# Cross-attention with ReLU features, then a top-2 expert feed-forward layer

A Trainium2 kernel in raw Bass, and a series of changes to it. Each change is traced through the code, then its result is given.

Each engine runs its own program, and the programs meet only through semaphores that count finished instructions and transfers. A first pass sums key-value products per batch, a second normalizes queries and forms the attention output, and a third projects it, adds bias and residual, normalizes again and computes router logits; sixteen tiles of 128 rows flow through mostly two-slot buffers with fixed lags between stages. Expert weights are loaded from the first pass on, scaled by a power of two and split into two FP16 halves, all but the last two units of them during the second and third passes. After the top-2 choice, tokens are given slots, gathered from DRAM by indirect DMA, sent through the experts and added to the output. Matmul results land in eight PSUM banks, which are refilled only after waits on the engines that read them.

## The inputs

The reference program's inputs, by name, type and shape:

~~~text
x: float32 [4, 512, 256]
ctx_1024: float32 [4, 512, 256]
mask_BxS2_ff1: float32 [4, 512]
L0_xattn_wq: float32 [256, 256]
L0_xattn_wk: float32 [256, 256]
L0_xattn_wv: float32 [256, 256]
L0_xattn_ln_gamma: float32 [256]
L0_xattn_ln_beta: float32 [256]
L0_xattn_dense_w: float32 [256, 256]
L0_xattn_dense_b: float32 [256]
L0_ffn_gate_w: float32 [8, 256]
L0_ffn_w1: float32 [8, 1024, 256]
L0_ffn_w2: float32 [8, 256, 1024]
~~~

## The kernel

This version passes the check below. Parts that the changes do not touch are left out, as marked.

~~~python
from contextlib import ExitStack
import concourse.bass as bass
import numpy as np
from concourse import mybir
F32 = mybir.dt.float32
F16 = mybir.dt.float16
BF16 = mybir.dt.bfloat16
I32 = mybir.dt.int32
U32 = mybir.dt.uint32
ALU = mybir.AluOpType
ACT = mybir.ActivationFunctionType
AX = mybir.AxisListType
P = 128
B, S, D = 4, 512, 256
N = B * S
DC = D // P
H, DH = 16, 16
HPC = P // DH
E, F, TOPK = 8, 1024, 2
FC = F // P
NT = N // P
NH = S // H
NLT = P // NH
TPB = S // P
ST = N * TOPK // P + E - 1
UNIT = D * F // P
VA = P + 2
KVW = P + HPC
NORM1, NORM2 = 2.0 ** 11, 2.0 ** 15
GATE_UP = 2.0 ** 12
PAD = N
EPS_IN, EPS_LN, EPS_K = 1e-5, 1e-6, 1e-6
CONSTS = {}
# ... lines 34 to 39 left out
CW = _at
# ... lines 41 to 43 left out
    def put(name, value):
        a, b = CONSTS[name]
        c[:, a:b] = value
# ... lines 47 to 61 left out
def build(nc, xq, xr, ctxT, maskT, wq, wkv, wd, gamma, beta, gbT, bd, gw, w1, w2, consts, out):
    x2_rows = nc.dram_tensor("x2_rows", [N + P, 2 * D], F16).ap()
    with ExitStack() as stack:
        def sb(name, shape, dt=F32):
            return stack.enter_context(nc.sbuf_tensor(name, shape, dt))
        def sem(name):
            return stack.enter_context(nc.semaphore(name))
        bank = [stack.enter_context(nc.psum_tensor(f"bank{i}", [P, 512], F32)) for i in range(8)]
# ... lines 70 to 79 left out
        vgamma_sb, vbeta_sb = vgb_sb[:, 0], vgb_sb[:, 1]
        w_sq = sb("w_sq", [P, 2 * E])
        w_root = sb("w_root", [P, 2 * E])
        w_scale = sb("w_scale", [P, 2 * E])
        unscale = sb("unscale", [P, E])
        bd_sb = sb("bd_sb", [1, D])
        bd_parts = sb("bd_parts", [1, 3, D], BF16)
        bias_rows = sb("bias_rows", [3, D], BF16)
        ones16 = sb("ones16", [3, P], BF16)
        c_sb = sb("c_sb", [P, CW])
        def const(name):
            a, b = CONSTS[name]
            return c_sb[:, a:b]
        ident = const("ident")
        x_sb = sb("x_sb", [P, NT, D])
# ... lines 95 to 114 left out
        def place(k):
            return w_sb[:, k + 1:k + 3].rearrange("p a (t d) -> p (a t) d", d=D)
# ... lines 117 to 124 left out
        z_sb = sb("z_sb", [P, 2, H])
        stat = {k: sb(f"stat_{k}", [P, 2, 6]) for k in "qor"}
        mv = {k: sb(f"mv_{k}", [P, 2, 2]) for k in "qor"}
        std = {k: sb(f"std_{k}", [P, 2, 1]) for k in "qor"}
        rs = {k: sb(f"rs_{k}", [P, 2, 1]) for k in "qor"}
        nmr = {k: sb(f"nmr_{k}", [P, 2, 1]) for k in "qor"}
        top_v = sb("top_v", [P, 2, 8])
        top_i = sb("top_i", [P, 2, 8], U32)
        carved = [0]
        def carve(*shape):
            size = int(np.prod(shape))
            a = carved[0]
            carved[0] += size
            names = "abc"[:len(shape)]
            spread = " ".join(names)
            return work1[:, a:a + size].rearrange(f"p ({spread}) -> p {spread}", **dict(zip(names, shape)))
# ... lines 141 to 171 left out
        slot_scale = carve(ST)
        def lent(a, n, dt=F16):
            return x_sb[:, a:a + 2 * n].rearrange("p (u n) d -> p u (n d)", u=2).bitcast(dt)
        hT_sb, xg_sb, gT_sb, y_sb = lent(0, 2), lent(8, 1), lent(10, 1), lent(12, 1, F32)
# ... lines 176 to 178 left out
        zero_sb = sb("zero_sb", [P, D])
        kv_ps, kvacc_ps = bank[0:4], bank[4:6]
        xT_ps, q_ps, qT_ps, att_ps = bank[6], (bank[7], bank[2]), bank[0], bank[1]
        aT_ps, o_ps, x2T_ps, lg_ps = bank[4], (bank[5], bank[1]), bank[2], bank[3]
        within_ps, total_ps, slots_ps = bank[6], bank[7], bank[0]
        h_ps, hT_ps, gT_ps, y_ps = bank[0:2], bank[2:4], bank[4][:, :].bitcast(F16), bank[5:7]
        total_sq = {(0, E): bank[3], (E, 2 * E - 2): bank[6], (2 * E - 2, 2 * E): bank[3]}
        consts_in, wkv_in, ctx_in, x_in = sem("consts_in"), sem("wkv_in"), [sem(f"ctx_in{i}") for i in range(4)], sem("x_in")
        small_in, late_in = sem("small_in"), sem("late_in")
        w1_in, w2_in = [sem(f"w1_in{i}") for i in range(2)], [sem(f"w2_in{i}") for i in range(E)]
        sq_done, sqsum_done, root_done, pow_done, clamp_done, inv_done, scale_done = (
            sem(n) for n in ("sq_done", "sqsum_done", "root_done", "pow_done", "clamp_done", "inv_done", "scale_done"))
        scaled_done = sem("scaled_done")
# ... lines 192 to 206 left out
            sem(n) for n in ("qTps_done", "qpT_done", "attps_done", "den_done", "z_done", "att_done"))
        head_done = sem("head_done")
        aTps_done, aT_done, o_done, on_done, ogamma_done, og_done = (
            sem(n) for n in ("aTps_done", "aT_done", "o_done", "on_done", "ogamma_done", "og_done"))
        x1_done, x2_done, x2Tps_done, x2T_done, lgps_done = (
            sem(n) for n in ("x1_done", "x2_done", "x2Tps_done", "x2T_done", "lgps_done"))
        bias_step, bias_in, ones16_done = sem("bias_step"), sem("bias_in"), sem("ones16_done")
        x2hi_done, x2lo_done = sem("x2hi_done"), sem("x2lo_done")
        x1_stored, x2_stored = ([sem(f"{n}{i}") for i in range(2)] for n in ("x1_stored", "x2_stored"))
        topv_done, topi_done, choicev_done, choicei_done = (
            sem(n) for n in ("topv_done", "topi_done", "choicev_done", "choicei_done"))
        stat_done = {k: sem(f"stat_done_{k}") for k in "qor"}
        mv_done = {k: sem(f"mv_done_{k}") for k in "qor"}
        std_done = {k: sem(f"std_done_{k}") for k in "qor"}
        rs_done = {k: sem(f"rs_done_{k}") for k in "qor"}
        nmr_done = {k: sem(f"nmr_done_{k}") for k in "qor"}
        slot_step, chosen_done, within_done, total_done, gdiff_done, gexp_done = (
# ... lines 224 to 234 left out
        SMALL, LATE = 3, 5
        def wait(eng, s, count):
            if not isinstance(count, int) or count > 0:
                eng.wait_ge(s, count)
        def plain(eng, *needs):
            eng.wait_ge(consts_in, 16)
            for s, count in needs:
                wait(eng, s, count)
        def live(t, n):
            return not isinstance(t, int) or 0 <= t < n
        def col(t):
            return bass.DynSlice(t, 1)
        def behind(t, u, k):
            return t - k, (u - k) % TPB
        def batch_of(t, u):
            return t // TPB if isinstance(t, int) else (t - u) // TPB
        def unit(k):
            return w_sb[:, col(k + 1)].rearrange("p a n -> p (a n)")
        def split(k):
            both = w_sb[:, col(k)].rearrange("p a n -> p (a n)").bitcast(F16)
            return both[:, 0:UNIT], both[:, UNIT:2 * UNIT]
        HALF = UNIT // 2
        CONV2, CONV3 = 3, 9
        SQ3 = CONV3 - 2
        SPLIT = 2 * (2 * E - 2)
        def pass1(eng, step):
            for t in range(TPB):
                step(t, t)
            with eng.Fori(1, B) as b:
                for u in range(TPB):
                    step(b * TPB + u, u)
            for t in range(NT, NT + 4):
                step(t, t % TPB)
        def pass23(eng, step, lag):
            first = lag + 2
            for t in range(first):
                step(t, t % 2)
            with eng.Fori(first // 2, NT // 2) as i:
                for u in range(2):
                    step(i * 2 + u, u)
            for t in range(NT, NT + lag):
                step(t, t % 2)
# ... lines 277 to 286 left out
        def _(sp):
# ... lines 288 to 296 left out
            with sp.Fori(1, B) as b:
                for u in range(TPB):
                    t = b * TPB + u
                    sp.wait_ge(kv_done, t - (TPB - 1))
                    sp.dma_start(ctx_sb[:, u], ctxT[:, col(t)].rearrange("p a c n -> p (a c) n")).then_inc(ctx_in[u], 16)
                sp.wait_ge(xq_in, b * 16)
                here = bass.DynSlice(b * TPB, TPB)
                sp.dma_start(xq_sb[:, here], xq[:, here]).then_inc(xq_in, 16)
            for dst, src in ((wq_sb[:, :, :], wq), (gbT_sb[:, :, :], gbT), (wd_sb[:, :, :], wd), (gw_sb[:, :, :], gw),
                             (bd_sb[:, :], bd)):
                sp.dma_start(dst, src).then_inc(late_in, 16)
            sp.wait_ge(zero_done, 1)
            sp.dma_start(x2_rows[N:N + P, :], zero_sb[:, :].bitcast(F16)).then_inc(zero_stored, 16)
# ... lines 310 to 312 left out
            def spread(b):
                sp.wait_ge(att_done, (b + 1) * TPB)
                for i in range(NLT):
                    sp.dma_start(heads_sb[b * NH:(b + 1) * NH, i::NLT, :],
                                 att_sb[i * NH:(i + 1) * NH, b * TPB:(b + 1) * TPB]).then_inc(spread_in[b], 16)
            for e in (0, 1):
                sp.dma_start(unit(E + e), w2[:, e]).then_inc(w2_in[e], 16)
            sp.wait_ge(bias_step, 5)
            for i in range(3):
                sp.dma_start(bias_rows[i:i + 1, :], bd_parts[:, i]).then_inc(bias_in, 16)
            for b in range(B):
                if b == B - 1:
                    sp.wait_ge(xTps_done, NT)
                    for e in (2, 3):
                        sp.dma_start(unit(E + e), w2[:, e]).then_inc(w2_in[e], 16)
                spread(b)
            for b in range(B):
                sp.wait_ge(spread_in[b], 16 * NLT)
            for e in (4, 5):
                sp.dma_start(unit(E + e), w2[:, e]).then_inc(w2_in[e], 16)
            def step(t, u):
                s, us = t - 4, u
                if live(s, NT):
                    wait(sp, x1_done, s + 1)
                    sp.dma_start(out[bass.DynSlice(s * P, P), :], x1_sb[:, us]).then_inc(x1_stored[us], 16)
                s, us = t - 7, (u - 7) % 2
                if live(s, NT):
                    wait(sp, x2lo_done, s + 1)
                    sp.dma_start(x2_rows[bass.DynSlice(s * P, P), :], x2p_sb[:, us]).then_inc(x2_stored[us], 16)
                if isinstance(t, int) and t == NT + 1:
                    sp.wait_ge(head_done, NT)
                    for e in (6, 7):
                        sp.dma_start(unit(E + e), w2[:, e]).then_inc(w2_in[e], 16)
            pass23(sp, step, LAG3)
        @block.tensor
        def _(pe):
            def transpose(dst, src, chunks, done, eye=ident):
                for c in range(chunks):
                    last = nc.tensor.transpose(dst[:, c * P:(c + 1) * P], src[:, c * P:(c + 1) * P], eye)
                last.then_inc(done, 1)
            def add_squares(a, b):
                pe.wait_ge(sq_done, b + 1)
                nc.tensor.matmul(total_sq[a, b][:, 0:b - a], const("ones"), w_sq[:, a:b],
                                 start=True, stop=True).then_inc(sqsum_done, 1)
            pe.wait_ge(wkv_in, 16)
            def step1(t, u):
                if live(t, NT):
                    wait(pe, ctx_in[u], 16 * ((t - u) // TPB + 1) if isinstance(t, int) else (t - u) * (16 // TPB) + 16)
                    wait(pe, vn_done, t - (TPB - 1))
                    for c in range(DC):
# ... lines 363 to 377 left out
            pe.wait_ge(consts_in, 16)
            pe.wait_ge(late_in, 16 * LATE)
            def step2(t, u):
                s, us = t - 4, u
                if live(s, NT):
                    wait(pe, qn_done, s + 1)
                    wait(pe, relu_q, s * DC)
                    transpose(qT_ps, qn_sb[:, us], DC, qTps_done)
                s, us = t - 1, (u - 1) % 2
                if live(s, NT):
                    if isinstance(s, int) and s == 1:
                        pe.wait_ge(vn_done, NT)
                    wait(pe, xT_done, s + 1)
                    wait(pe, qn_done, s - 1)
                    for c in range(DC):
                        last = nc.tensor.matmul(q_ps[us][:, 0:D], xT_sb[:, us, c * P:(c + 1) * P], wq_sb[:, c, :],
                                                start=(c == 0), stop=(c == DC - 1))
                    last.then_inc(q_done, 1)
                s, us = t - 5, (u - 5) % 2
                if live(s, NT):
                    b = s // TPB
                    wait(pe, kvbd_done, (b + 1) * DC)
                    wait(pe, kvsum_done, (b + 1) * DC)
                    wait(pe, qpT_done, s + 1)
                    wait(pe, att_done, s)
                    batch = kvbd[:, col(b)].rearrange("p a c n -> p (a c) n")
                    for c in range(DC):
                        last = nc.tensor.matmul(att_ps[:, c * KVW:(c + 1) * KVW], qpT_sb[:, us, c * P:(c + 1) * P],
                                                batch[:, c, :], start=True, stop=True)
                    last.then_inc(attps_done, 1)
                if live(t, NT):
                    wait(pe, xn_done, t + 1)
                    wait(pe, xT_done, t)
                    transpose(xT_ps, xn_sb[:, u], DC, xTps_done)
                if isinstance(t, int) and t == CONV2 - 1:
                    add_squares(0, E)
            pass23(pe, step2, LAG2)
            pe.wait_ge(kvbd_done, DC * B)
            pe.wait_ge(ones16_done, 1)
            pe.wait_ge(bias_in, 16 * 3)
            def step3(t, u):
                s, us = t - 6, u
                if live(s, NT):
                    wait(pe, x2_done, s + 1)
                    wait(pe, x2T_done, s)
                    transpose(x2T_ps, x2_sb[:, us], DC, x2Tps_done)
                if live(t, NT):
                    wait(pe, head_done, t + 1)
                    wait(pe, aT_done, t)
                    transpose(aT_ps, head_sb[:, u], DC, aTps_done)
                s, us = t - 7, (u - 7) % 2
                if live(s, NT):
                    wait(pe, x2T_done, s + 1)
                    wait(pe, topi_done, s)
                    for c in range(DC):
                        last = nc.tensor.matmul(lg_ps[:, 0:E], x2T_sb[:, us, c * P:(c + 1) * P], gw_sb[:, c, :],
                                                start=(c == 0), stop=(c == DC - 1))
                    last.then_inc(lgps_done, 1)
                s, us = t - 1, (u - 1) % 2
                if live(s, NT):
                    wait(pe, aT_done, s + 1)
                    wait(pe, on_done, s - 1)
                    for c in range(DC):
                        nc.tensor.matmul(o_ps[us][:, 0:D], aT_sb[:, us, c * P:(c + 1) * P], wd_sb[:, c, :],
                                         start=(c == 0), stop=False)
                    nc.tensor.matmul(o_ps[us][:, 0:D], ones16[:, :], bias_rows[:, :],
                                     start=False, stop=True).then_inc(o_done, 1)
                if isinstance(t, int) and t == CONV3 - 1:
                    add_squares(E, 2 * E - 2)
            pass23(pe, step3, LAG3)
            pe.wait_ge(chosen_done, 1)
            flat = chosen[:, :, :].rearrange("p t e -> p (t e)")
            nc.tensor.matmul(within_ps[:, 0:NT * E], const("tri"), flat, start=True, stop=True).then_inc(within_done, 1)
            nc.tensor.matmul(total_ps[:, 0:NT * E], const("ones"), flat, start=True, stop=True).then_inc(total_done, 1)
            add_squares(2 * E - 2, 2 * E)
            for k in range(TOPK * NT):
# ... lines 454 to 460 left out
            pe.wait_ge(ident16_done, 1)
            pe.wait_ge(wlo_done, 2 * E)
            def rows_T(j, par):
                wait(pe, gathered[par], (j - par) * 8 + 16)
                wait(pe, gT_done, j)
                transpose(gT_ps, xg_sb[:, par], 2 * DC, gTps_done, ident16[:, :])
            def expert(j, layer):
                e = pe.value_load(exp_i[0:1, col(j)], min_val=0, max_val=E - 1)
                return split(layer * E + e)
# ... lines 470 to 506 left out
            layer1(0, 0)
            pe.wait_ge(wlo_done, SPLIT + 2)
            pass4(pe, step4)
        @block.scalar
        def _(act):
            def norm(dst, src, r, m, done):
                nc.scalar.activation(dst, src, ACT.Identity, bias=m, scale=r).then_inc(done, 1)
            def root(k, s, us, eps):
                wait(act, mv_done[k], s + 1)
                nc.scalar.activation(std[k][:, us], mv[k][:, us, 1:2], ACT.Sqrt, bias=const(eps)).then_inc(std_done[k], 1)
            def sum_squares(k, before, need, count, dst=squares):
                plain(act, (need, count), (sq_done, before))
                nc.scalar.activation(dst, unit(k), ACT.Square, accum_out=w_sq[:, col(k)]).then_inc(sq_done, 1)
            def roots(a, b, parts):
                act.wait_ge(sqsum_done, parts)
                nc.scalar.activation(w_root[:, a:b], total_sq[a, b][:, 0:b - a], ACT.Sqrt).then_inc(root_done, 1)
            def leading(k, half, count, scaled=False):
                a, b = half * HALF, (half + 1) * HALF
                if scaled:
                    plain(act, (scaled_done, (count + 1) // 2))
                    nc.scalar.copy(split(k)[0][:, a:b], unit(k)[:, a:b]).then_inc(whi_done, 1)
                else:
                    plain(act, (wlo_done, count - half))
                    nc.scalar.activation(split(k)[0][:, a:b], unit(k)[:, a:b], ACT.Copy,
                                         scale=w_scale[:, col(k)]).then_inc(whi_done, 1)
            act.wait_ge(consts_in, 16)
            def step1(t, u):
                par = u % 2
                if live(t, NT):
# ... lines 536 to 538 left out
                    nc.scalar.activation(kv_std[:, par], kv_mv[:, par, :, 1], ACT.Sqrt,
                                         bias=const("eps_ln")).then_inc(kvstd_done, 1)
                s, us = t - 1, (u - 1) % TPB
                par = us % 2
# ... lines 543 to 559 left out
                if live(t, NT):
                    a, b = u % 2 * HALF, (u % 2 + 1) * HALF
                    act.dma_start(unit(e)[:, a:b], w1[:, col(e)].rearrange("p a n -> p (a n)")[:, a:b]).then_inc(w1_in[odd], 16)
            pass1(act, step1)
            act.wait_ge(late_in, 16 * LATE)
            act.wait_ge(xmvcopy_done, B)
            nc.scalar.activation(x_std[:, :], x_mv[:, :, 1], ACT.Sqrt, bias=const("eps_in")).then_inc(xstd_done, 1)
            def step2(t, u):
                s, us = t - 1, (u - 1) % 2
                if live(s, NT):
                    wait(act, xTps_done, s + 1)
                    nc.scalar.copy(xT_sb[:, us], xT_ps[:, 0:D]).then_inc(xT_done, 1)
                s, us = t - 3, (u - 3) % 2
                if live(s, NT):
                    wait(act, nmr_done["q"], s + 1)
                    norm(qn_sb[:, us], q_ps[us][:, 0:D], rs["q"][:, us], nmr["q"][:, us], qn_done)
                s, us = t - 4, u
                if live(s, NT):
                    wait(act, qTps_done, s + 1)
                    wait(act, qpT_done, s - 1)
                    for c in range(DC):
                        nc.scalar.activation(qr_sb[:, us, c * P:(c + 1) * P], qT_ps[:, c * P:(c + 1) * P], ACT.Relu,
                                             bias=gbT_sb[:, 1, c:c + 1], scale=gbT_sb[:, 0, c:c + 1]).then_inc(relu_q, 1)
                s, us = t - 2, u
                if live(s, NT):
                    root("q", s, us, "eps_ln")
                if isinstance(t, int) and t == CONV2 - 1:
                    sum_squares(E - 1, E, w1_in[1], 16 * E, w_sb[:, 0])
                    roots(0, E, 1)
                if isinstance(t, int) and t == CONV2:
                    act.wait_ge(scale_done, 1)
                i, half = t - CONV2, (u - CONV2) % 2
                if live(i, 2 * E):
                    leading((i - half) // 2, half, i, scaled=half == 1)
            pass23(act, step2, LAG2)
            act.wait_ge(wlo_done, 2 * E)
            for e in range(4):
                sum_squares(E + e, E + e + 1, w2_in[e], 16, w_sb[:, E])
            def step3(t, u):
                s, us = t - 1, (u - 1) % 2
                if live(s, NT):
                    wait(act, aTps_done, s + 1)
                    nc.scalar.copy(aT_sb[:, us], aT_ps[:, 0:D]).then_inc(aT_done, 1)
                s, us = t - 3, (u - 3) % 2
                if live(s, NT):
                    wait(act, nmr_done["o"], s + 1)
                    norm(on_sb[:, us], o_ps[us][:, 0:D], rs["o"][:, us], nmr["o"][:, us], on_done)
                s, us = t - 6, u
                if live(s, NT):
                    wait(act, x2_done, s + 1)
                    wait(act, x2_stored[us], (s - us) * 8)
                    nc.scalar.copy(x2p_sb[:, us, 0:D], x2_sb[:, us]).then_inc(x2hi_done, 1)
                    wait(act, x2Tps_done, s + 1)
                    wait(act, lgps_done, s - 1)
                    nc.scalar.copy(x2T_sb[:, us], x2T_ps[:, 0:D]).then_inc(x2T_done, 1)
                s, us = t - 2, u
                if live(s, NT):
                    root("o", s, us, "eps_ln")
                s, us = t - 4, u
                if live(s, NT):
                    root("r", s, us, "eps_in")
                if isinstance(t, int) and SQ3 <= t < CONV3:
                    e = 4 + t - SQ3
                    sum_squares(E + e, E + e + 1, w2_in[e], 16)
                if isinstance(t, int) and t == CONV3 - 1:
                    roots(E, 2 * E - 2, 2)
                    act.wait_ge(scale_done, 2)
                i, half = t - CONV3, (u - CONV3) % 2
                if live(i, 2 * E - 4):
                    leading(E + (i - half) // 2, half, 2 * E + i)
            pass23(act, step3, LAG3)
            act.wait_ge(gdiff_done, 1)
            nc.scalar.activation(gdiff[:, 1], gdiff[:, 0], ACT.Exp).then_inc(gexp_done, 1)
            act.wait_ge(wlo_done, SPLIT)
            for e in (E - 2, E - 1):
                sum_squares(E + e, E + e + 1, w2_in[e], 16, w_sb[:, 2 * E - 2])
            roots(2 * E - 2, 2 * E, 3)
            act.wait_ge(scale_done, 3)
            for i, k in enumerate((2 * E - 2, 2 * E - 1)):
                nc.scalar.activation(unit(k), unit(k), ACT.Copy, scale=w_scale[:, k:k + 1]).then_inc(scaled_done, 1)
                act.wait_ge(scaled_done, E + i + 1)
                act.wait_ge(wlo_done, SPLIT + i)
                nc.scalar.copy(split(k)[0], unit(k)).then_inc(whi_done, 1)
            act.wait_ge(slots_done, 1)
# ... lines 644 to 657 left out
            def gated(j, par):
                wait(act, yps_done, j + 1)
                wait(act, added, (j - 1) * 16)
                nc.scalar.mul(y_sb[:, par], y_ps[par][:, 0:D], slot_gate[:, col(j)]).then_inc(y_done, 1)
            pass4(act, step4)
            gated(ST - 1, (ST - 1) % 2)
        @block.gpsimd
        def _(pool):
            nc.gpsimd.memset(zero_sb[:, :], 0.0).then_inc(zero_done, 1)
            pool.wait_ge(small_in, 16 * SMALL)
            def step1(t, u):
                s, us = t - 1, (u - 1) % 2
                if live(s, NT):
                    wait(pool, kn_done, s + 1)
                    wait(pool, kp_done, s - 1)
                    nc.gpsimd.tensor_tensor(k_g[:, us], k_n[:, us], gamma_sb[:, :], ALU.mult).then_inc(kvgamma_done, 1)
                    wait(pool, kvgamma_done, s + 1)
                    nc.gpsimd.tensor_tensor(k_g[:, us], k_g[:, us], beta_sb[:, :], ALU.add).then_inc(kvbeta_done, 1)
            pass1(pool, step1)
            nc.gpsimd.memset(ones16[:, :], 1.0).then_inc(ones16_done, 1)
            pool.wait_ge(late_in, 16 * LATE)
            for i in range(3):
                pool.wait_ge(bias_step, 2 * i)
                nc.gpsimd.tensor_copy(bd_parts[:, i], bd_sb[:, :]).then_inc(bias_step, 1)
                if i < 2:
                    pool.wait_ge(bias_step, 2 * i + 1)
                    nc.gpsimd.tensor_tensor(bd_sb[:, :], bd_sb[:, :], bd_parts[:, i], ALU.subtract).then_inc(bias_step, 1)
            pool.wait_ge(x_in, 16)
            def step2(t, u):
                if live(t, NT):
                    row = x_sb[:, col(t)].rearrange("p a d -> p (a d)")
                    nc.gpsimd.tensor_tensor(row, row, beta_sb[:, :], ALU.add).then_inc(xb_done, 1)
                i, half = t - CONV2 + 1, (u - CONV2 + 1) % 2
                if isinstance(i, int) and i == 0:
                    pool.wait_ge(scale_done, 1)
                if half == 0 and live(i, 2 * E):
                    raw = unit(i // 2)[:, HALF:]
                    nc.gpsimd.tensor_tensor(raw, raw, w_scale[:, col(i // 2)].to_broadcast([P, HALF]), ALU.mult).then_inc(scaled_done, 1)
                i, half = t - CONV2 - 1, (u - CONV2 - 1) % 2
                if half == 1 and live(i, 2 * E):
                    k = (i - half) // 2
                    plain(pool, (whi_done, i + 1))
                    hi, lo = split(k)
                    nc.gpsimd.tensor_tensor(lo[:, HALF:], unit(k)[:, HALF:], hi[:, HALF:], ALU.subtract).then_inc(wlo_done, 1)
            pass23(pool, step2, LAG2)
            for b in range(B):
                pool.wait_ge(spread_in[b], 16 * NLT)
            def step3(t, u):
                if live(t, NT):
                    wait(pool, aTps_done, t - 1)
                    nc.gpsimd.tensor_copy(head_sb[:, u].rearrange("p (n e) -> p n e", e=DH),
                                          heads_sb[:, :, bass.DynSlice(t * DH, DH)]).then_inc(head_done, 1)
                s, us = t - 3, (u - 3) % 2
                if live(s, NT):
                    wait(pool, on_done, s + 1)
                    nc.gpsimd.tensor_tensor(on_sb[:, us], on_sb[:, us], gamma_sb[:, :], ALU.mult).then_inc(og_done, 1)
                s, us = t - 6, u
                if live(s, NT):
                    wait(pool, x2hi_done, s + 1)
                    nc.gpsimd.tensor_tensor(x2p_sb[:, us, D:], x2_sb[:, us], x2p_sb[:, us, 0:D], ALU.subtract).then_inc(x2lo_done, 1)
            pass23(pool, step3, LAG3)
            for i, k in enumerate((2 * E - 2, 2 * E - 1)):
                pool.wait_ge(whi_done, SPLIT + i + 1)
                hi, lo = split(k)
                nc.gpsimd.tensor_tensor(lo, unit(k), hi, ALU.subtract).then_inc(wlo_done, 1)
            pool.wait_ge(slot_done, 1)
            for par in range(2):
# ... lines 725 to 727 left out
            def gather(j, par, copied, before):
                nc.gpsimd.tensor_copy(grow_sb[:, par], slot_row[:, col(j)]).then_inc(copied, 1)
                plain(pool, (copied, before))
                nc.gpsimd.indirect_dma_start(
                    out=xg_sb[:, par], out_offset=None, in_=x2_rows,
                    in_offset=bass.IndirectOffsetOnAxis(ap=grow_sb[:, par], axis=0)).then_inc(gathered[par], 16)
            def step4(j, par):
                if live(j + 3, ST):
# ... lines 736 to 738 left out
                wait(pool, added, j * 16)
                nc.gpsimd.tensor_copy(row_sb[:, par], slot_row[:, col(j)]).then_inc(row_done, 1)
                plain(pool, (row_done, j + 1), (y_done, j + 1))
                nc.gpsimd.indirect_dma_start(
# ... lines 743 to 752 left out
        def _(dve):
            def stats(k, s, us, src):
                nc.vector.bn_stats(stat[k][:, us], src).then_inc(stat_done[k], 1)
                plain(dve, (stat_done[k], s + 1))
                nc.vector.bn_aggr(mv[k][:, us], stat[k][:, us]).then_inc(mv_done[k], 1)
            def inverse(k, s, us, used):
                wait(dve, std_done[k], s + 1)
                if used is not None:
                    wait(dve, used, s - 1)
                nc.vector.reciprocal(rs[k][:, us], std[k][:, us]).then_inc(rs_done[k], 1)
            def shift(k, s, us):
                wait(dve, rs_done[k], s + 1)
                nc.vector.scalar_tensor_tensor(nmr[k][:, us], mv[k][:, us, 0:1], -1.0, rs[k][:, us],
                                               ALU.mult, ALU.mult).then_inc(nmr_done[k], 1)
            def scales(a, b, parts, norm):
                bits = w_root[:, a:b].bitcast(I32)
                dve.wait_ge(root_done, parts)
                nc.vector.tensor_scalar(bits, bits, 0x7F800000, None, ALU.bitwise_and).then_inc(pow_done, 1)
                dve.wait_ge(pow_done, parts)
                nc.vector.tensor_scalar(w_root[:, a:b], w_root[:, a:b], 2.0 ** -60, None, ALU.max).then_inc(clamp_done, 1)
                dve.wait_ge(clamp_done, parts)
                nc.vector.reciprocal(w_scale[:, a:b], w_root[:, a:b]).then_inc(inv_done, 1)
                dve.wait_ge(inv_done, parts)
                nc.vector.tensor_scalar(w_scale[:, a:b], w_scale[:, a:b], norm / 2, None, ALU.mult).then_inc(scale_done, 1)
            def rest(k, a, b, count):
                wait(dve, whi_done, count + 1)
                hi, lo = split(k)
                nc.vector.scalar_tensor_tensor(lo[:, a:b], unit(k)[:, a:b], w_scale[:, col(k)], hi[:, a:b],
                                               ALU.mult, ALU.subtract).then_inc(wlo_done, 1)
# ... lines 782 to 791 left out
            def step1(t, u):
# ... lines 793 to 812 left out
                if live(s, NT):
                    wait(dve, kvbeta_done, s + 1)
                    wait(dve, acc_done, s - 1)
                    nc.vector.tensor_scalar(kp_sb[:, us], k_g[:, us], 0.0, EPS_K, ALU.max, ALU.add).then_inc(kp_done, 1)
                if live(r, NT):
                    wait(dve, kvnmr_done, r + 1)
# ... lines 819 to 821 left out
                if live(q, NT):
                    if uq == 0:
                        wait(dve, xq_in, 16 * (q // TPB) + 16)
                    if uq == 0:
                        wait(dve, xmvcopy_done, q // TPB)
                    nc.vector.bn_stats(x_stat[:, uq % 2], xq_sb[:, col(q)].rearrange("p a d -> p (a d)")).then_inc(xstat_done, 1)
                if live(s, NT):
                    nc.vector.tensor_copy(va_sb[:, us, :, P:VA], masks_sb[:, col(s)].to_broadcast([P, DC, 2])).then_inc(vmask_done, 1)
                if live(q, NT):
                    plain(dve, (xstat_done, q + 1))
# ... lines 832 to 854 left out
            def step2(t, u):
                r, ur = t - 3, (u - 3) % 2
                if live(r, NT):
                    inverse("q", r, ur, qn_done)
                s, us = t - 5, (u - 5) % 2
                if live(s, NT):
                    wait(dve, relu_q, (s + 1) * DC)
                    nc.vector.tensor_scalar(qpT_sb[:, us], qr_sb[:, us], EPS_K, None, ALU.add).then_inc(qpT_done, 1)
                s, us = t - 6, u
                if live(s, NT):
                    wait(dve, attps_done, s + 1)
                    both = att_ps[:, 0:DC * KVW].rearrange("p (c n) -> p c n", c=DC)
                    z = z_sb[:, us].rearrange("p (c h) -> p c h", c=DC)
                    nc.vector.tensor_scalar(z, both[:, :, P:KVW], EPS_K, None, ALU.add).then_inc(den_done, 1)
                if live(r, NT):
                    shift("q", r, ur)
                if live(s, NT):
                    wait(dve, den_done, s + 1)
                    nc.vector.reciprocal(z_sb[:, us], z_sb[:, us]).then_inc(z_done, 1)
                if live(t, NT):
                    wait(dve, xTps_done, t - 1)
                    nc.vector.tensor_scalar(xn_sb[:, u], xq_sb[:, col(t)].rearrange("p a d -> p (a d)"), x_mv[:, col(t), 0],
                                            x_rs[:, col(t)], ALU.subtract, ALU.mult).then_inc(xn_done, 1)
                if live(s, NT):
                    wait(dve, z_done, s + 1)
                    rows = att_sb[:, col(s)].rearrange("p a d -> p (a d)")
                    for c in range(DC):
                        last = nc.vector.tensor_tensor(
                            rows[:, c * P:(c + 1) * P].rearrange("p (h e) -> p h e", h=HPC),
                            both[:, c, 0:P].rearrange("p (h e) -> p h e", h=HPC),
                            z[:, c, :].unsqueeze(2).to_broadcast([P, HPC, DH]), ALU.mult)
                    last.then_inc(att_done, 1)
                s, us = t - 2, u
                if live(s, NT):
                    wait(dve, q_done, s + 1)
                    stats("q", s, us, q_ps[us][:, 0:D])
                if isinstance(t, int) and t == CONV2:
                    scales(0, E, 1, NORM1)
                i, half = t - CONV2 - 1, (u - CONV2 - 1) % 2
                if half == 0 and live(i, 2 * E):
                    rest((i - half) // 2, 0, HALF, i)
            pass23(dve, step2, LAG2)
            dve.wait_ge(xb_done, NT)
            def step3(t, u):
                s, us = t - 8, u
                if live(s, NT):
                    wait(dve, lgps_done, s + 1)
                    if us == 0:
                        wait(dve, choicev_done, s // 2)
                        wait(dve, choicei_done, s // 2)
                r, ur = t - 3, (u - 3) % 2
                s, us = t - 5, (u - 5) % 2
                if live(r, NT):
                    inverse("o", r, ur, None)
                if live(s, NT):
                    inverse("r", s, us, None)
                if live(r, NT):
                    shift("o", r, ur)
                if live(s, NT):
                    wait(dve, rs_done["r"], s + 1)
                    wait(dve, x2lo_done, s - 1)
                    wait(dve, x2Tps_done, s - 1)
                    nc.vector.tensor_scalar(x2_sb[:, us], x1_sb[:, us], mv["r"][:, us, 0:1], rs["r"][:, us],
                                            ALU.subtract, ALU.mult).then_inc(x2_done, 1)
                s, us = t - 8, u
                if live(s, NT):
                    plain(dve)
                    nc.vector.max(top_v[:, us], lg_ps[:, 0:E]).then_inc(topv_done, 1)
                s, us = t - 4, u
                if live(s, NT):
                    wait(dve, og_done, s + 1)
                    wait(dve, x1_stored[us], (s - us) * 8)
                    nc.vector.tensor_tensor(x1_sb[:, us], on_sb[:, us], x_sb[:, col(s)].rearrange("p a d -> p (a d)"),
                                            ALU.add).then_inc(x1_done, 1)
                s, us = t - 2, u
                if live(s, NT):
                    wait(dve, o_done, s + 1)
                    stats("o", s, us, o_ps[us][:, 0:D])
                s, us = t - 8, u
                if live(s, NT):
                    plain(dve, (topv_done, s + 1))
                    nc.vector.max_index(top_i[:, us], top_v[:, us], lg_ps[:, 0:E]).then_inc(topi_done, 1)
                s, us = t - 4, u
                if live(s, NT):
                    wait(dve, x1_done, s + 1)
                    stats("r", s, us, x1_sb[:, us])
                s, us = t - 8, u
                if live(s, NT) and us == 1:
                    pair = bass.DynSlice(s - 1, 2)
                    nc.vector.tensor_copy(choice_v[:, :, pair], top_v[:, :, 0:TOPK].rearrange("p t k -> p k t")).then_inc(choicev_done, 1)
                    wait(dve, topi_done, s + 1)
                    nc.vector.tensor_copy(choice_i[:, :, pair], top_i[:, :, 0:TOPK].rearrange("p t k -> p k t")).then_inc(choicei_done, 1)
                if isinstance(t, int) and t == CONV3 - 1:
                    scales(E, 2 * E - 2, 2, NORM2)
                i, half = t - CONV3 - 1, (u - CONV3 - 1) % 2
                if live(i, 2 * E - 4):
                    rest(E + (i - half) // 2, half * HALF, (half + 1) * HALF, 2 * E + i)
            pass23(dve, step3, LAG3)
            steps = [0]
            def chain(ins):
                steps[0] += 1
                ins.then_inc(slot_step, 1)
                dve.wait_ge(slot_step, steps[0])
            tt, ts = nc.vector.tensor_tensor, nc.vector.tensor_scalar
            dve.wait_ge(choicev_done, NT // 2)
            dve.wait_ge(choicei_done, NT // 2)
            experts = const("iota_e").unsqueeze(1)
            for k in range(TOPK):
                chain(tt(onehot[:, k], choice_i[:, k].unsqueeze(2).to_broadcast([P, NT, E]),
                         experts.to_broadcast([P, NT, E]), ALU.is_equal))
            tt(chosen[:, :, :], onehot[:, 0], onehot[:, 1], ALU.add).then_inc(chosen_done, 1)
            tt(gdiff[:, 0], choice_v[:, 1], choice_v[:, 0], ALU.subtract).then_inc(gdiff_done, 1)
            dve.wait_ge(total_done, 1)
            chain(nc.vector.tensor_copy(totT[:, :, :], total_ps[:, 0:NT * E].rearrange("p (t e) -> p e t", e=E)))
# ... lines 969 to 993 left out
            for k in range(TOPK):
                a, b = k * NT, (k + 1) * NT
                chain(ts(load[:, a:b, 0], const("token"), 1.0, None, ALU.add))
            chain(ts(gate_c[:, :], gate[:, :, :].rearrange("p k t -> p (k t)"), GATE_UP, None, ALU.mult))
            chain(nc.vector.tensor_copy(load[:, :, 1], gate_c[:, :]))
            chain(tt(load[:, :, 2], gate_c[:, :], load[:, :, 1], ALU.subtract))
            scales(2 * E - 2, 2 * E, 3, NORM2)
            for k in range(TOPK):
                a, b = k * NT, (k + 1) * NT
                chain(tt(in_row[:, a:b, :], row_f[:, a:b].unsqueeze(2).to_broadcast([P, NT, P]),
                         const("iota_p").unsqueeze(1).to_broadcast([P, NT, P]), ALU.is_equal))
                chain(tt(in_tile[:, a:b, :], tile_f[:, a:b].unsqueeze(2).to_broadcast([P, NT, ST]),
                         const("iota_st").unsqueeze(1).to_broadcast([P, NT, ST]), ALU.is_equal))
# ... lines 1007 to 1031 left out
            def step4(j, par):
                for half in range(2):
                    a, b = half * 512, (half + 1) * 512
                    wait(dve, hhi_done, j * 2 + half + 1)
                    nc.vector.tensor_tensor(hT_sb[:, 1, a:b], hT_ps[half][:, :], hT_sb[:, 0, a:b], ALU.subtract).then_inc(hlo_done, 1)
                if live(j + 2, ST):
                    rows_out(j + 2, par)
# ... lines 1039 to 1041 left out
def kernel(x, ctx_1024, mask_BxS2_ff1, L0_xattn_wq, L0_xattn_wk, L0_xattn_wv, L0_xattn_ln_gamma, L0_xattn_ln_beta,
# ... lines 1043 to 1045 left out
    def chunked(w):
        return np.asarray(w).reshape(DC, P, -1).transpose(1, 0, 2)
# ... lines 1048 to 1067 left out
    args = [nc.dram_tensor(name, a.shape, F32, kind="ExternalInput").ap() for name, a in arrays.items()]
    out = nc.dram_tensor("out", [N + P, D], F32, kind="ExternalOutput").ap()
# ... lines 1070 to 1074 left out
~~~

## The check

Each version is built for the chip and then run in the instruction-level simulator with its race detector on. The run must end, and the outputs must be finite and agree with the reference within bounds. A version can fail by a data race (a PSUM bank conflict among them), a semaphore race, a deadlock, NaN or inf, wrong values, a read of memory that it has not written, or a refusal by the build. The simulator fills memory that was never written with NaN and refuses most reads of bytes that still belong to an earlier tile.

## Change 1, to the kernel above

~~~diff
--- before.py
+++ after.py
@@ -4,7 +4,6 @@
 from concourse import mybir
 F32 = mybir.dt.float32
 F16 = mybir.dt.float16
-BF16 = mybir.dt.bfloat16
 I32 = mybir.dt.int32
 U32 = mybir.dt.uint32
 ALU = mybir.AluOpType
@@ -83,9 +82,6 @@
         w_scale = sb("w_scale", [P, 2 * E])
         unscale = sb("unscale", [P, E])
         bd_sb = sb("bd_sb", [1, D])
-        bd_parts = sb("bd_parts", [1, 3, D], BF16)
-        bias_rows = sb("bias_rows", [3, D], BF16)
-        ones16 = sb("ones16", [3, P], BF16)
         c_sb = sb("c_sb", [P, CW])
         def const(name):
             a, b = CONSTS[name]
@@ -210,7 +206,6 @@
             sem(n) for n in ("aTps_done", "aT_done", "o_done", "on_done", "ogamma_done", "og_done"))
         x1_done, x2_done, x2Tps_done, x2T_done, lgps_done = (
             sem(n) for n in ("x1_done", "x2_done", "x2Tps_done", "x2T_done", "lgps_done"))
-        bias_step, bias_in, ones16_done = sem("bias_step"), sem("bias_in"), sem("ones16_done")
         x2hi_done, x2lo_done = sem("x2hi_done"), sem("x2lo_done")
         x1_stored, x2_stored = ([sem(f"{n}{i}") for i in range(2)] for n in ("x1_stored", "x2_stored"))
         topv_done, topi_done, choicev_done, choicei_done = (
@@ -317,9 +312,6 @@
                                  att_sb[i * NH:(i + 1) * NH, b * TPB:(b + 1) * TPB]).then_inc(spread_in[b], 16)
             for e in (0, 1):
                 sp.dma_start(unit(E + e), w2[:, e]).then_inc(w2_in[e], 16)
-            sp.wait_ge(bias_step, 5)
-            for i in range(3):
-                sp.dma_start(bias_rows[i:i + 1, :], bd_parts[:, i]).then_inc(bias_in, 16)
             for b in range(B):
                 if b == B - 1:
                     sp.wait_ge(xTps_done, NT)
@@ -413,8 +405,6 @@
                     add_squares(0, E)
             pass23(pe, step2, LAG2)
             pe.wait_ge(kvbd_done, DC * B)
-            pe.wait_ge(ones16_done, 1)
-            pe.wait_ge(bias_in, 16 * 3)
             def step3(t, u):
                 s, us = t - 6, u
                 if live(s, NT):
@@ -440,7 +430,7 @@
                     for c in range(DC):
                         nc.tensor.matmul(o_ps[us][:, 0:D], aT_sb[:, us, c * P:(c + 1) * P], wd_sb[:, c, :],
                                          start=(c == 0), stop=False)
-                    nc.tensor.matmul(o_ps[us][:, 0:D], ones16[:, :], bias_rows[:, :],
+                    nc.tensor.matmul(o_ps[us][:, 0:D], const("ones")[0:1, :], bd_sb[0:1, :],
                                      start=False, stop=True).then_inc(o_done, 1)
                 if isinstance(t, int) and t == CONV3 - 1:
                     add_squares(E, 2 * E - 2)
@@ -674,14 +664,6 @@
                     wait(pool, kvgamma_done, s + 1)
                     nc.gpsimd.tensor_tensor(k_g[:, us], k_g[:, us], beta_sb[:, :], ALU.add).then_inc(kvbeta_done, 1)
             pass1(pool, step1)
-            nc.gpsimd.memset(ones16[:, :], 1.0).then_inc(ones16_done, 1)
-            pool.wait_ge(late_in, 16 * LATE)
-            for i in range(3):
-                pool.wait_ge(bias_step, 2 * i)
-                nc.gpsimd.tensor_copy(bd_parts[:, i], bd_sb[:, :]).then_inc(bias_step, 1)
-                if i < 2:
-                    pool.wait_ge(bias_step, 2 * i + 1)
-                    nc.gpsimd.tensor_tensor(bd_sb[:, :], bd_sb[:, :], bd_parts[:, i], ALU.subtract).then_inc(bias_step, 1)
             pool.wait_ge(x_in, 16)
             def step2(t, u):
                 if live(t, NT):
@@ -899,9 +881,6 @@
                 s, us = t - 8, u
                 if live(s, NT):
                     wait(dve, lgps_done, s + 1)
-                    if us == 0:
-                        wait(dve, choicev_done, s // 2)
-                        wait(dve, choicei_done, s // 2)
                 r, ur = t - 3, (u - 3) % 2
                 s, us = t - 5, (u - 5) % 2
                 if live(r, NT):
@@ -910,8 +889,6 @@
                     inverse("r", s, us, None)
                 if live(r, NT):
                     shift("o", r, ur)
-                if live(s, NT):
-                    wait(dve, rs_done["r"], s + 1)
                     wait(dve, x2lo_done, s - 1)
                     wait(dve, x2Tps_done, s - 1)
                     nc.vector.tensor_scalar(x2_sb[:, us], x1_sb[:, us], mv["r"][:, us, 0:1], rs["r"][:, us],
~~~

The change replaces the three-part BF16 bias by one matmul of `const("ones")` with `bd_sb`, drops the waits on `choicev_done` and `choicei_done`, and moves the `x2_sb` normalization under `live(r, NT)`. Two things are to be checked: whether `top_v` and `top_i` are overwritten only after the choice copies read them, and whether `x2_sb` is written for every tile `s` after its `rs_done["r"]`.

The choice copies stand late in a step with `us == 1`, first at t = 9, where s = 1. Slot 0 of `top_v` is next written by `max` at t = 10. In between, `shift("o", r, ur)` waits on `rs_done["o"]`, raised by a reciprocal issued behind the copies on the vector queue. From t = 20 on r is at least 17, that wait is absent, and queue order alone remains. None of this is reached before t = 9.

At t = 3, r = 0 and s = -2. The `x2_sb` instruction now sits under `live(r, NT)`, so it is issued here with us = (3 - 5) % 2 = 0. Its waits ask for s - 1 = -3, for which `wait` emits nothing. It reads `mv["r"][:, us, 0:1]`. `bn_aggr` in `stats("r", s, us, x1_sb[:, us])` fills that slot with s = t - 4, so first at t = 4. The read comes one step before the first write.

A second fault lies later: r ends at 15 when s is 13, so tiles 14 and 15 are never normalized, and `rs["r"]` is read without its wait. The read at t = 3 precedes both.

Verdict: it reads memory that it has not written, or goes out of bounds.

Result: the version read memory that it had not written, or went out of bounds.

~~~text
RuntimeError: Attempt to read data for sbuf tensor mv_r (id: 46) accessed memory that's uninitialized
~~~

## Change 2, to the kernel above

~~~diff
--- before.py
+++ after.py
@@ -4,7 +4,6 @@
 from concourse import mybir
 F32 = mybir.dt.float32
 F16 = mybir.dt.float16
-BF16 = mybir.dt.bfloat16
 I32 = mybir.dt.int32
 U32 = mybir.dt.uint32
 ALU = mybir.AluOpType
@@ -83,9 +82,6 @@
         w_scale = sb("w_scale", [P, 2 * E])
         unscale = sb("unscale", [P, E])
         bd_sb = sb("bd_sb", [1, D])
-        bd_parts = sb("bd_parts", [1, 3, D], BF16)
-        bias_rows = sb("bias_rows", [3, D], BF16)
-        ones16 = sb("ones16", [3, P], BF16)
         c_sb = sb("c_sb", [P, CW])
         def const(name):
             a, b = CONSTS[name]
@@ -210,7 +206,6 @@
             sem(n) for n in ("aTps_done", "aT_done", "o_done", "on_done", "ogamma_done", "og_done"))
         x1_done, x2_done, x2Tps_done, x2T_done, lgps_done = (
             sem(n) for n in ("x1_done", "x2_done", "x2Tps_done", "x2T_done", "lgps_done"))
-        bias_step, bias_in, ones16_done = sem("bias_step"), sem("bias_in"), sem("ones16_done")
         x2hi_done, x2lo_done = sem("x2hi_done"), sem("x2lo_done")
         x1_stored, x2_stored = ([sem(f"{n}{i}") for i in range(2)] for n in ("x1_stored", "x2_stored"))
         topv_done, topi_done, choicev_done, choicei_done = (
@@ -317,9 +312,6 @@
                                  att_sb[i * NH:(i + 1) * NH, b * TPB:(b + 1) * TPB]).then_inc(spread_in[b], 16)
             for e in (0, 1):
                 sp.dma_start(unit(E + e), w2[:, e]).then_inc(w2_in[e], 16)
-            sp.wait_ge(bias_step, 5)
-            for i in range(3):
-                sp.dma_start(bias_rows[i:i + 1, :], bd_parts[:, i]).then_inc(bias_in, 16)
             for b in range(B):
                 if b == B - 1:
                     sp.wait_ge(xTps_done, NT)
@@ -413,8 +405,6 @@
                     add_squares(0, E)
             pass23(pe, step2, LAG2)
             pe.wait_ge(kvbd_done, DC * B)
-            pe.wait_ge(ones16_done, 1)
-            pe.wait_ge(bias_in, 16 * 3)
             def step3(t, u):
                 s, us = t - 6, u
                 if live(s, NT):
@@ -440,7 +430,7 @@
                     for c in range(DC):
                         nc.tensor.matmul(o_ps[us][:, 0:D], aT_sb[:, us, c * P:(c + 1) * P], wd_sb[:, c, :],
                                          start=(c == 0), stop=False)
-                    nc.tensor.matmul(o_ps[us][:, 0:D], ones16[:, :], bias_rows[:, :],
+                    nc.tensor.matmul(o_ps[us][:, 0:D], const("ones")[0:1, :], bd_sb[0:1, :],
                                      start=False, stop=True).then_inc(o_done, 1)
                 if isinstance(t, int) and t == CONV3 - 1:
                     add_squares(E, 2 * E - 2)
@@ -674,14 +664,6 @@
                     wait(pool, kvgamma_done, s + 1)
                     nc.gpsimd.tensor_tensor(k_g[:, us], k_g[:, us], beta_sb[:, :], ALU.add).then_inc(kvbeta_done, 1)
             pass1(pool, step1)
-            nc.gpsimd.memset(ones16[:, :], 1.0).then_inc(ones16_done, 1)
-            pool.wait_ge(late_in, 16 * LATE)
-            for i in range(3):
-                pool.wait_ge(bias_step, 2 * i)
-                nc.gpsimd.tensor_copy(bd_parts[:, i], bd_sb[:, :]).then_inc(bias_step, 1)
-                if i < 2:
-                    pool.wait_ge(bias_step, 2 * i + 1)
-                    nc.gpsimd.tensor_tensor(bd_sb[:, :], bd_sb[:, :], bd_parts[:, i], ALU.subtract).then_inc(bias_step, 1)
             pool.wait_ge(x_in, 16)
             def step2(t, u):
                 if live(t, NT):
@@ -918,7 +900,7 @@
                                             ALU.subtract, ALU.mult).then_inc(x2_done, 1)
                 s, us = t - 8, u
                 if live(s, NT):
-                    plain(dve)
+                    plain(dve, (lgps_done, s + 1))
                     nc.vector.max(top_v[:, us], lg_ps[:, 0:E]).then_inc(topv_done, 1)
                 s, us = t - 4, u
                 if live(s, NT):
~~~

The change adds the bias to `o_ps` by one F32 matmul of `const("ones")` with `bd_sb`, removes the BF16 parts and their semaphores, and repeats the `lgps_done` wait before `max`. Two things are to be checked: whether `bd_sb` and the ones row have landed before the tensor engine reads them, and whether every remaining wait keeps its increments without the GpSimd bias code.

SP issues five loads in one loop, the last being `(bd_sb[:, :], bd)`, and each adds 16 to `late_in`. The tensor engine passes `pe.wait_ge(consts_in, 16)` and `pe.wait_ge(late_in, 16 * LATE)`, which is 80, before `step2` and so before `step3`. Eighty needs all five loads in full, so `bd_sb` and the constants have landed. The `ALU.subtract` that rewrote `bd_sb` leaves with the split. The operands are [1, 128] and [1, 256], so every row of the product is the bias, and `start=False` adds it to the group that `start=(c == 0)` opened.

`bias_step`, `bias_in` and `ones16_done` lose their increments and their waits together: 5 on SP, 48 and 1 on the tensor engine. GpSimd drops its `late_in` wait, but its `step2` reads `x_sb` after `x_in`, `beta_sb` after `small_in`, and `w_scale` after `scale_done`. `o_done` still rises once per tile, on the new matmul. The added wait asks for `lgps_done` at s + 1, a count already met at the head of the same step.

Verdict: it passes the check.

Result: the version passed the check.

## Change 3, on top of change 2

~~~diff
--- before.py
+++ after.py
@@ -124,6 +124,7 @@
         std = {k: sb(f"std_{k}", [P, 2, 1]) for k in "qor"}
         rs = {k: sb(f"rs_{k}", [P, 2, 1]) for k in "qor"}
         nmr = {k: sb(f"nmr_{k}", [P, 2, 1]) for k in "qor"}
+        lg_sb = sb("lg_sb", [P, 2, E])
         top_v = sb("top_v", [P, 2, 8])
         top_i = sb("top_i", [P, 2, 8], U32)
         carved = [0]
@@ -208,8 +209,8 @@
             sem(n) for n in ("x1_done", "x2_done", "x2Tps_done", "x2T_done", "lgps_done"))
         x2hi_done, x2lo_done = sem("x2hi_done"), sem("x2lo_done")
         x1_stored, x2_stored = ([sem(f"{n}{i}") for i in range(2)] for n in ("x1_stored", "x2_stored"))
-        topv_done, topi_done, choicev_done, choicei_done = (
-            sem(n) for n in ("topv_done", "topi_done", "choicev_done", "choicei_done"))
+        lg_done, topv_done, topi_done, choicev_done, choicei_done = (
+            sem(n) for n in ("lg_done", "topv_done", "topi_done", "choicev_done", "choicei_done"))
         stat_done = {k: sem(f"stat_done_{k}") for k in "qor"}
         mv_done = {k: sem(f"mv_done_{k}") for k in "qor"}
         std_done = {k: sem(f"std_done_{k}") for k in "qor"}
@@ -878,12 +879,6 @@
             pass23(dve, step2, LAG2)
             dve.wait_ge(xb_done, NT)
             def step3(t, u):
-                s, us = t - 8, u
-                if live(s, NT):
-                    wait(dve, lgps_done, s + 1)
-                    if us == 0:
-                        wait(dve, choicev_done, s // 2)
-                        wait(dve, choicei_done, s // 2)
                 r, ur = t - 3, (u - 3) % 2
                 s, us = t - 5, (u - 5) % 2
                 if live(r, NT):
@@ -893,15 +888,15 @@
                 if live(r, NT):
                     shift("o", r, ur)
                 if live(s, NT):
-                    wait(dve, rs_done["r"], s + 1)
+                    shift("r", s, us)
                     wait(dve, x2lo_done, s - 1)
                     wait(dve, x2Tps_done, s - 1)
                     nc.vector.tensor_scalar(x2_sb[:, us], x1_sb[:, us], mv["r"][:, us, 0:1], rs["r"][:, us],
                                             ALU.subtract, ALU.mult).then_inc(x2_done, 1)
                 s, us = t - 8, u
                 if live(s, NT):
-                    plain(dve, (lgps_done, s + 1))
-                    nc.vector.max(top_v[:, us], lg_ps[:, 0:E]).then_inc(topv_done, 1)
+                    wait(dve, lgps_done, s + 1)
+                    nc.vector.tensor_copy(lg_sb[:, us], lg_ps[:, 0:E]).then_inc(lg_done, 1)
                 s, us = t - 4, u
                 if live(s, NT):
                     wait(dve, og_done, s + 1)
@@ -914,18 +909,19 @@
                     stats("o", s, us, o_ps[us][:, 0:D])
                 s, us = t - 8, u
                 if live(s, NT):
-                    plain(dve, (topv_done, s + 1))
-                    nc.vector.max_index(top_i[:, us], top_v[:, us], lg_ps[:, 0:E]).then_inc(topi_done, 1)
+                    plain(dve, (lg_done, s + 1))
+                    nc.vector.max(top_v[:, us], lg_sb[:, us]).then_inc(topv_done, 1)
                 s, us = t - 4, u
                 if live(s, NT):
                     wait(dve, x1_done, s + 1)
                     stats("r", s, us, x1_sb[:, us])
                 s, us = t - 8, u
-                if live(s, NT) and us == 1:
-                    pair = bass.DynSlice(s - 1, 2)
-                    nc.vector.tensor_copy(choice_v[:, :, pair], top_v[:, :, 0:TOPK].rearrange("p t k -> p k t")).then_inc(choicev_done, 1)
+                if live(s, NT):
+                    plain(dve, (topv_done, s + 1))
+                    nc.vector.max_index(top_i[:, us], top_v[:, us], lg_sb[:, us]).then_inc(topi_done, 1)
+                    nc.vector.tensor_copy(choice_v[:, :, col(s)].rearrange("p k a -> p (k a)"), top_v[:, us, 0:TOPK]).then_inc(choicev_done, 1)
                     wait(dve, topi_done, s + 1)
-                    nc.vector.tensor_copy(choice_i[:, :, pair], top_i[:, :, 0:TOPK].rearrange("p t k -> p k t")).then_inc(choicei_done, 1)
+                    nc.vector.tensor_copy(choice_i[:, :, col(s)].rearrange("p k a -> p (k a)"), top_i[:, us, 0:TOPK]).then_inc(choicei_done, 1)
                 if isinstance(t, int) and t == CONV3 - 1:
                     scales(E, 2 * E - 2, 2, NORM2)
                 i, half = t - CONV3 - 1, (u - CONV3 - 1) % 2
@@ -938,8 +934,8 @@
                 ins.then_inc(slot_step, 1)
                 dve.wait_ge(slot_step, steps[0])
             tt, ts = nc.vector.tensor_tensor, nc.vector.tensor_scalar
-            dve.wait_ge(choicev_done, NT // 2)
-            dve.wait_ge(choicei_done, NT // 2)
+            dve.wait_ge(choicev_done, NT)
+            dve.wait_ge(choicei_done, NT)
             experts = const("iota_e").unsqueeze(1)
             for k in range(TOPK):
                 chain(tt(onehot[:, k], choice_i[:, k].unsqueeze(2).to_broadcast([P, NT, E]),
~~~

The change copies each tile's logits from `lg_ps` to `lg_sb`, runs `max` and `max_index` there, fills `choice_v` and `choice_i` per tile, and calls `shift("r", s, us)`. Two things are to be checked: whether `top_v` and `top_i` are reused only after the choice copies have read them, and whether `rs["r"]` is complete before the `x2_sb` instruction reads it.

`top_v` and `top_i` have two slots, so tile s + 2 reuses the slot of tile s. The copies of tile s come late in step t, behind its `max` and `max_index`. In step t + 1 the vector engine issues `max` for tile s + 1 and then waits for `topv_done` at s + 2 before `max_index`. That `max` stands behind both copies, and the Trainium skill's PSUM page calls VectorE's queue strict FIFO, so its completion puts the copies in the past. The writes for tile s + 2 come in step t + 2. Within a tile, `lg_done`, `topv_done` and `topi_done` at s + 1 hold `max`, `max_index` with the first copy, and the second copy. The final waits ask for `NT` = 16, and the copies now run sixteen times.

`inverse("r", s, us, None)` raises `rs_done["r"]` once per tile. `shift("r", s, us)` begins with `wait(dve, rs_done[k], s + 1)`, and the `x2_sb` instruction is issued after that wait, so this tile's reciprocal has completed. The shift itself writes only `nmr["r"]`, while `x2_sb` is formed from `mv["r"]` and `rs["r"]`.

Verdict: it passes the check.

Result: the version passed the check.

## Change 4, on top of change 3

~~~diff
--- before.py
+++ after.py
@@ -419,7 +419,7 @@
                 s, us = t - 7, (u - 7) % 2
                 if live(s, NT):
                     wait(pe, x2T_done, s + 1)
-                    wait(pe, topi_done, s)
+                    wait(pe, lg_done, s)
                     for c in range(DC):
                         last = nc.tensor.matmul(lg_ps[:, 0:E], x2T_sb[:, us, c * P:(c + 1) * P], gw_sb[:, c, :],
                                                 start=(c == 0), stop=(c == DC - 1))
@@ -895,8 +895,8 @@
                                             ALU.subtract, ALU.mult).then_inc(x2_done, 1)
                 s, us = t - 8, u
                 if live(s, NT):
-                    wait(dve, lgps_done, s + 1)
-                    nc.vector.tensor_copy(lg_sb[:, us], lg_ps[:, 0:E]).then_inc(lg_done, 1)
+                    plain(dve, (lgps_done, s + 1))
+                    nc.vector.max(top_v[:, us], lg_ps[:, 0:E]).then_inc(topv_done, 1)
                 s, us = t - 4, u
                 if live(s, NT):
                     wait(dve, og_done, s + 1)
~~~

The change makes the tensor engine wait on `lg_done` instead of `topi_done` before refilling `lg_ps`, and puts a `max` on `lg_ps` where the copy to `lg_sb` stood. Two things are to be checked: whether `lg_done` receives the increments that its waits count, and whether `lg_sb` holds the tile's logits when `max` and `max_index` read it.

In the version it starts from, `.then_inc(lg_done, 1)` hangs on the copy into `lg_sb`, and this diff replaces that line. The new `max` on `lg_ps` raises `topv_done` instead. Two waits still count `lg_done`: `wait(pe, lg_done, s)`, empty for s = 0 but asking for 1 at s = 1, and `plain(dve, (lg_done, s + 1))`, asking for 1 at s = 0. The count stays 0.

At t = 8 the vector engine runs the new `max` and `stats("o", ...)`, then stops before the `max` on `lg_sb`. The tensor engine stops at the logits of tile 1. `stats("r", ...)` for tile 4 stands behind the stopped `max`, so `mv_done["r"]` stays at 4, and ScalarE's `root("r", s, us, "eps_in")` needs 5. ScalarE therefore never reaches its t = 9 `norm`. `on_done` stays at 6, and GpSimd at t = 9 needs 7.

`lg_sb` has lost its writer too, so `max` would read unwritten logits, and `topv_done` would rise twice per tile. The wait stands in front of that read, so the run stops there first.

Verdict: it deadlocks.

Result: the version deadlocked.

~~~text
DeadlockException: Deadlock detected!
simulate(): machine quiescent with 18 timeline(s) still parked — deadlock:
  The program has branches, so an instruction said to be still to come may never run.
  Core 0: DVE is stuck at I-4676 (Max, kernel.py:913): lg_done (Sem194) is 0 and must be >= 1. Nothing found on this core adds to it.
  Core 0: PE is stuck at I-679 (Matmult, kernel.py:424): lg_done (Sem194) is 0 and must be >= 1. Nothing found on this core adds to it.
  Core 0: PL is stuck at I-3590 (TensorTensor, kernel.py:696): on_done (Sem180) is 6 and must be >= 7. ACT I-3006 (Activation, kernel.py:504) would add 1, but comes 6 instructions after I-2995, where ACT is stuck; 5 more instructions would add to it.
  Core 0: ACT is stuck a
~~~

## Change 5, on top of change 3

~~~diff
--- before.py
+++ after.py
@@ -419,7 +419,7 @@
                 s, us = t - 7, (u - 7) % 2
                 if live(s, NT):
                     wait(pe, x2T_done, s + 1)
-                    wait(pe, topi_done, s)
+                    wait(pe, lg_done, s)
                     for c in range(DC):
                         last = nc.tensor.matmul(lg_ps[:, 0:E], x2T_sb[:, us, c * P:(c + 1) * P], gw_sb[:, c, :],
                                                 start=(c == 0), stop=(c == DC - 1))
@@ -879,6 +879,12 @@
             pass23(dve, step2, LAG2)
             dve.wait_ge(xb_done, NT)
             def step3(t, u):
+                s, us = t - 8, u
+                if live(s, NT):
+                    wait(dve, lgps_done, s + 1)
+                    if us == 0:
+                        wait(dve, choicev_done, s // 2)
+                        wait(dve, choicei_done, s // 2)
                 r, ur = t - 3, (u - 3) % 2
                 s, us = t - 5, (u - 5) % 2
                 if live(r, NT):
~~~

The change lets the tensor engine refill `lg_ps` after `lg_done` instead of `topi_done`, and puts waits on `lgps_done`, `choicev_done` and `choicei_done` at the head of the vector engine's `step3`. Two things are to be checked: whether the copy to `lg_sb` is the last read of `lg_ps` for its tile, and whether those waits can be met by work issued earlier.

In the version it starts from, `nc.vector.tensor_copy(lg_sb[:, us], lg_ps[:, 0:E])` raises `lg_done`, and both `max` and `max_index` read `lg_sb[:, us]`. The copy is thus the one read of `lg_ps` per tile. The tensor engine asks for `lg_done` at s before writing tile s, so tiles 0 to s - 1 have been copied out. Refilling early leaves `lg_sb` alone: its slot is rewritten two tiles later, after the wait on `topi_done` at s + 1 has closed the `max_index` that reads it.

The head wait on `lgps_done` at s + 1 stands in step s + 8. The matmul that raises it belongs to the tensor engine's step s + 7. It needs `x2T_done` at s + 1, which rests on `x2_sb` written in the vector engine's step s + 5, and `lg_done` at s, from the copy in step s + 7. Neither lies behind the wait. For even s the other two ask `choicev_done` and `choicei_done` for s // 2. The copies now run per tile, so s increments of each were issued in earlier steps, enough for s // 2. For s = 0 neither of these two is emitted.

Verdict: it passes the check.

Result: the version passed the check.
